# A change to a kernel

A Trainium2 kernel in Tile for eight cores. Each change is traced through the code before it is run; then its result is given, and at the end why.

## The inputs

From the reference program:

~~~python
kernel_name = 'mk_sandwich_d2_jaxref_r4_b7c72c'
~~~

The reference program's inputs, by name, type and shape, before any split over the cores:

~~~text
L0_attn_x: bfloat16 [8, 512, 512]
L0_ffn_factors: bfloat16 [8, 512, 512]
L0_ffn_bias: bfloat16 [512]
L1_attn_norm_scale: bfloat16 [512]
L1_attn_split_scale: bfloat16 [512]
L1_attn_Wq: bfloat16 [512, 512]
L1_attn_Wk: bfloat16 [128, 512]
L1_attn_Wv: bfloat16 [128, 512]
L1_attn_Wo: bfloat16 [512, 512]
L1_ffn_gate_w: bfloat16 [1408, 512]
L1_ffn_up_w: bfloat16 [1408, 512]
L1_ffn_down_w: bfloat16 [512, 1408]
L1_ffn_gate_s: bfloat16 [1408]
L1_ffn_up_s: bfloat16 [1408]
L1_ffn_down_s: bfloat16 [512]
~~~

## The kernel

This version passes the check below.

~~~python
from concourse import bass, mybir
from concourse.masks import make_identity
F32 = mybir.dt.float32
BF = mybir.dt.bfloat16
ACTF = mybir.ActivationFunctionType
OP = mybir.AluOpType
AX = mybir.AxisListType
ALL = ("core_a", "core_b", "hbm")
EPS = 1e-5
NT = 4
D = 512
def input_shard_spec():
    return {
        "L0_attn_x": (ALL, None, None),
        "L0_ffn_factors": (None, ALL, None),
        "L1_attn_Wq": (ALL, None),
        "L1_attn_Wk": (ALL, None),
        "L1_attn_Wv": (ALL, None),
        "L1_attn_Wo": (None, ALL),
        "L1_ffn_gate_w": (ALL, None),
        "L1_ffn_up_w": (ALL, None),
        "L1_ffn_down_w": (None, ALL),
        "L1_ffn_gate_s": (ALL,),
        "L1_ffn_up_s": (ALL,),
    }
def kernel(tc, ins, outs):
    nc = tc.nc
    V, S, G, T = nc.vector, nc.scalar, nc.gpsimd, nc.tensor
    RG = [list(range(8))]
    out = outs[0]
    ins = {k: v[tuple(slice(None) for _ in v.shape)] for k, v in ins.items()}
    sb_cm = tc.tile_pool(name="sb", bufs=1)
    ps_cm = tc.tile_pool(name="ps", bufs=1, space=bass.MemoryType.PSUM)
    with sb_cm as sb, ps_cm as ps:
        def bank(name, tag, bufs):
            return ps.tile([128, 512], F32, name=name, tag=tag, bufs=bufs)
        def sT_(name):
            return ps.tile([128, 2, 512], F32, name=name, tag="sT", bufs=1)
        def po_(name):
            return bank(name, "po", 2)
        def acc(name):
            return bank(name, "ff", 3)
        def ch(name):
            return bank(name, "ch", 1)
        def tp(name):
            return ps.tile([128, 4, 128], BF, name=name, tag="ch", bufs=1)
        def ptile(name, shape, dt=F32, bufs=1, tag=None):
            return sb.tile(shape, dt, name=name, tag=tag or name, bufs=bufs)
        S.preload_act_table_set("natural_log_exp_and_others")
        xt = ptile("xt", [128, NT, D], BF)
        for t in range(NT):
            nc.sync.dma_start(out=xt[:, t, :], in_=ins["L0_attn_x"][0, t * 128:(t + 1) * 128, :])
        fac = ptile("fac", [128, 4, D], BF)
        for a in range(4):
            nc.sync.dma_start(out=fac[:, a, :], in_=ins["L0_ffn_factors"][2 * a:2 * a + 2].rearrange("b d e -> (b d) e"))
        vec = ptile("vec", [128, 128], BF)
        aw = ptile("aw", [128, D], BF)
        wo = ptile("wo", [128, 4, 64], BF)
        gn0 = ptile("gn0", [128, D], BF)
        gn1 = ptile("gn1", [128, D], BF)
        un0 = ptile("un0", [128, D], BF)
        un1 = ptile("un1", [128, D], BF)
        dn = ptile("dn", [128, 4, 176], BF)
        bb = ptile("bb", [128, D], BF)
        warm = ptile("warm", [128, D], BF)
        V.memset(warm[:], 0.0)
        ident = ptile("ident", [128, 128], BF)
        make_identity(nc, ident[:])
        epst = ptile("epst", [128, 1])
        V.memset(epst[:], EPS)
        avg = ptile("avg", [128, 128], BF)
        V.memset(avg[:], 1.0 / D)
        G.memset(vec[:], 0.0)
        nhalf = ptile("nhalf", [128, 1])
        G.memset(nhalf[:], -0.5)
        nc.sync.dma_start(out=vec[0:4, :], in_=ins["L1_attn_norm_scale"].rearrange("(a b) -> a b", b=128))
        nc.sync.dma_start(out=vec[4:8, :], in_=ins["L1_attn_split_scale"].rearrange("(a b) -> a b", b=128))
        nc.sync.dma_start(out=aw[0:64, :], in_=ins["L1_attn_Wq"][:, :])
        nc.sync.dma_start(out=aw[64:80, :], in_=ins["L1_attn_Wk"][:, :])
        nc.sync.dma_start(out=aw[80:96, :], in_=ins["L1_attn_Wv"][:, :])
        nc.sync.dma_start(out=vec[8:12, :], in_=ins["L1_ffn_down_s"].rearrange("(a b) -> a b", b=128))
        for i, nm in enumerate(("L1_ffn_gate_s", "L1_ffn_up_s")):
            nc.sync.dma_start(out=vec[12 + 2 * i:13 + 2 * i, :], in_=ins[nm][0:128].unsqueeze(0))
            nc.sync.dma_start(out=vec[13 + 2 * i:14 + 2 * i, 0:48], in_=ins[nm][128:176].unsqueeze(0))
        nc.sync.dma_start(out=bb[:], in_=ins["L0_ffn_bias"].unsqueeze(0).broadcast_to((128, D)))
        nc.sync.dma_start(out=wo[:], in_=ins["L1_attn_Wo"].rearrange("(b p) h -> p b h", p=128))
        nc.sync.dma_start(out=gn0[:], in_=ins["L1_ffn_gate_w"][0:128, :])
        nc.sync.dma_start(out=gn1[0:48, :], in_=ins["L1_ffn_gate_w"][128:176, :])
        nc.sync.dma_start(out=un0[:], in_=ins["L1_ffn_up_w"][0:128, :])
        nc.sync.dma_start(out=un1[0:48, :], in_=ins["L1_ffn_up_w"][128:176, :])
        nc.sync.dma_start(out=dn[:], in_=ins["L1_ffn_down_w"].rearrange("(b p) i -> p b i", p=128))
        F8 = ptile("F8", [128, 4, D], BF)
        A8 = ptile("A8", [128, 8, 4, 96], BF)
        WO8 = ptile("WO8", [128, 4, D], BF)
        GU8 = ptile("GU8", [128, 8, 4, 352], BF)
        D8 = ptile("D8", [128, 8, D], BF)
        DR8 = ptile("DR8", [128, 3, D], BF)
        OB = [ptile(f"OB{t}", [128, 8, D], BF) for t in range(NT)]
        coll = tc.collective(
            replica_groups=RG, sems=10,
            shared_outs=[F8[:], A8[:], WO8[:], GU8[:], D8[:], DR8[:]] + [o[:] for o in OB])
        cc = coll.__enter__()
        def bcast(dst, src, pat, k, sizes=None):
            inc = cc.remote_dma_broadcast_einops(dst, src, remote_sem=cc.sems[k], repeat=pat, sizes=sizes)
            cc.wait_inc(cc.sems[k], inc, acquire=[dst])
        def run(gens):
            live = [[t0, i, g] for i, (t0, g) in enumerate(gens)]
            while live:
                live.sort(key=lambda e: (e[0], e[1]))
                e = live[0]
                try:
                    e[0] += next(e[2])
                except StopIteration:
                    live.remove(e)
        def low(gen, off):
            while True:
                with tc.high_priority(offset=-off):
                    try:
                        d = next(gen)
                    except StopIteration:
                        return
                yield d
        def small(name, w=1, bufs=4):
            return sb.tile([128, w], F32, name=name, tag=name, bufs=bufs)
        def bn(src, name):
            st = sb.tile([128, 6], F32, name="st", tag="st", bufs=4)
            V.bn_stats(st[:], src)
            mv = small("mv_" + name, 2)
            V.bn_aggr(mv[:], st[:])
            return mv
        def pow_rstd(v, scale, name):
            a = small("pa_" + name)
            G.tensor_scalar(a[:], v, scale, EPS, OP.mult, OP.add)
            r = small("pr_" + name)
            G.tensor_tensor(r[:], a[:], nhalf[:], OP.pow)
            return r
        def act_pow(v, scale, bias, p, name):
            a = small("la_" + name)
            S.activation(a[:], v, ACTF.Ln, scale=scale, bias=bias)
            r = small("lr_" + name)
            S.activation(r[:], a[:], ACTF.Exp, scale=p)
            return r
        def center_evac(p, rows, dst, scale):
            tmp = sb.tile([128, D], BF, name="cev", tag="cev", bufs=2)
            sm = small("cevs")
            S.activation(tmp[0:rows, :], p[0:rows, :], ACTF.Copy, scale=scale, accum_out=sm[0:rows, :])
            mn = small("cevm")
            V.tensor_scalar(mn[0:rows, :], sm[0:rows, :], 1.0 / D, None, OP.mult)
            V.tensor_scalar(dst, tmp[0:rows, :], mn[0:rows, :], None, OP.subtract)
        def keep_warm(n, w=512):
            pz = po_("warmp")
            for _ in range(n):
                T.matmul(pz[:, 0:w], lhsT=warm[:, 0:128], rhs=warm[:, 0:w], start=True, stop=True)
        keep_warm(9)
        sel = ptile("sel", [128, 64], BF)
        h = ptile("h", [128, NT, D], BF)
        Sp = [(po_ if i < 2 else acc)(f"S{i}") for i in range(4)]
        hT = ptile("hT", [128, 4, 512], BF)
        m0, r0 = [], []
        def ln0(t):
            V.tensor_scalar(h[:, t, :], xt[:, t, :], m0[t][:, 0:1], r0[t][:], OP.subtract, OP.mult)
            for i in range(4):
                T.matmul(Sp[i][:], lhsT=h[:, t, i * 128:(i + 1) * 128], rhs=h[:, t, :], start=(t == 0), stop=(t == NT - 1))
        for t in range(NT):
            mv = bn(xt[:, t, :], "x")
            m0.append(mv)
            r0.append(act_pow(mv[:, 1:2], 1.0, epst[:], -0.5, "x"))
            if t == 0:
                V.tensor_tensor(sel[:], ident[:, 0:64], ident[:, 64:128], OP.add)
            if t >= 1:
                ln0(t - 1)
        ln0(NT - 1)
        def gen_F():
            pF = po_("pF")
            for a in range(4):
                T.matmul(pF[0:64, :], lhsT=sel[:], rhs=fac[:, a, :], start=(a == 0), stop=(a == 3))
            yield 1.0
            Fm = ptile("Fm", [64, D], BF)
            center_evac(pF, 64, Fm[:], 8.0 ** -0.5)
            bcast(F8[:], Fm[:], "R (k j) e -> S (R j) k e", 0, {"j": 16})
            yield 0.1
        vT = ptile("vT", [128, 16])
        nsT = ptile("nsT", [128, 4])
        Am0 = ptile("Am0", [128, 4, 96], BF)
        Am = ptile("Am", [128, 4, 96], BF)
        WT = ptile("WT", [128, 4, 512], BF)
        V1 = ptile("V1", [128, 4, 2, 65], BF)
        G.memset(V1[:, :, :, 64:65], 1.0)
        AQ = ptile("AQ", [128, 4, 4, 2, 64], BF)
        AK = ptile("AK", [128, 4, 8, 16], BF)
        def hTt(t, eng):
            p = tp("hTp")
            for j in range(4):
                T.transpose(p[:, j, :], h[:, t, j * 128:(j + 1) * 128], ident[:])
            (V.tensor_copy if eng == "v" else S.copy)(hT[:, :, t * 128:(t + 1) * 128], p[:])
        pws = []
        def gen_soft(i):
            nm = small("nmax")
            V.tensor_reduce(nm[:], Sp[i][:], axis=AX.X, op=OP.max, negate=True)
            yield 0.8
            P = sb.tile([128, D], BF, name="P", tag="P", bufs=4)
            Z = small("Z0")
            S.activation(P[:], Sp[i][:], ACTF.Exp, bias=nm[:], accum_out=Z[:])
            yield 0.8
            rz = small("rz0")
            V.reciprocal(rz[:], Z[:])
            dz = sb.tile([128, 128], BF, name="dz", tag="dz", bufs=4)
            V.tensor_scalar(dz[:], ident[:], rz[:], None, OP.mult)
            yield 0.4
            if i == 0:
                pws.append(sT_("pw01"))
            pw = pws[0][:, i, :] if i < 2 else acc("pw")[:]
            for j in range(4):
                T.matmul(pw[:, j * 128:(j + 1) * 128], lhsT=P[:, j * 128:(j + 1) * 128], rhs=dz[:], start=True, stop=True)
            yield 0.6
            (S.copy if i % 2 == 0 else V.tensor_copy)(WT[:, :, i * 128:(i + 1) * 128], pw.rearrange("p (j c) -> p j c", j=4))
        def gen_hT():
            for t in range(NT):
                hTt(t, "v")
                yield 1.0
        def gen_A():
            vp = tp("vp")
            T.transpose(vp[:, 0, :], vec[:], ident[:])
            yield 0.4
            V.tensor_copy(vT[:], vp[:, 0, 0:16])
            V.tensor_tensor(nsT[:], vT[:, 0:4], vT[:, 4:8], OP.mult)
            pA = ch("pA")
            pAv = pA[:, 0:384].rearrange("p (k o) -> p k o", k=4)
            for k in range(4):
                T.matmul(pAv[:, k, :], lhsT=aw[0:96, k * 128:(k + 1) * 128], rhs=ident[0:96, 0:96], start=True, stop=True)
            yield 0.8
            V.tensor_tensor(Am0[:], pAv, nsT[:].unsqueeze(2).broadcast_to((128, 4, 96)), OP.mult)
            yield 0.8
            pC = ch("pC")
            for k in range(4):
                T.matmul(pC[:, 0:96], lhsT=avg[:], rhs=Am0[:, k, :], start=(k == 0), stop=(k == 3))
            yield 0.6
            V.tensor_tensor(Am[:], Am0[:], pC[:, 0:96].unsqueeze(1).broadcast_to((128, 4, 96)), OP.subtract)
            bcast(A8[:].rearrange("p r k o -> p r (k o)"), Am[:].rearrange("p k o -> p (k o)"), "R p f -> S p R f", 1)
            yield 0.1
        def gen_bias():
            bs = small("bs")
            S.activation(bb[:], bb[:], ACTF.Copy, accum_out=bs[:])
            bm = small("bm")
            G.tensor_scalar(bm[:], bs[:], 1.0 / D, None, OP.mult)
            G.tensor_scalar(bb[:], bb[:], bm[:], None, OP.subtract)
            yield 0.1
        def gen_AQ():
            for k in range(4):
                G.tensor_copy(AQ[:, k], A8[:, :, k, 0:64].rearrange("p (g m) o -> p m g o", g=2))
                G.tensor_copy(AK[:, k], A8[:, :, k, 64:80])
                yield 0.8
        for i in range(4):
            for _ in gen_soft(i):
                pass
        run([(0, gen_F()), (0.4, gen_hT()), (1.0, gen_A()), (6.0, gen_bias())])
        def gen_wo():
            pW = po_("pW")
            for b in range(4):
                T.matmul(pW[0:64, b * 128:(b + 1) * 128], lhsT=wo[:, b, :], rhs=ident[:], start=True, stop=True)
            yield 0.6
            Wom = ptile("Wom", [64, D], BF)
            center_evac(pW, 64, Wom[:], 1.0)
            bcast(WO8[:], Wom[:], "R (k j) e -> S (R j) k e", 2, {"j": 16})
            yield 0.1
        GR = ptile("GR", [128, 4, 2, 3, 8, 16], BF)
        def gen_gu():
            dg = [ptile(f"dgg{i}", [128, 128], BF) for i in range(4)]
            for i in range(4):
                G.tensor_scalar(dg[i][:], ident[:], vT[:, 12 + i:13 + i], None, OP.mult)
            yield 1.0
            GUm = ptile("GUm", [128, 4, 352], BF)
            for k in range(4):
                pg = po_("pg")
                ks = slice(k * 128, (k + 1) * 128)
                T.matmul(pg[:, 0:128], lhsT=gn0[:, ks], rhs=dg[0][:], start=True, stop=True)
                T.matmul(pg[:, 176:304], lhsT=un0[:, ks], rhs=dg[2][:], start=True, stop=True)
                T.matmul(pg[:, 128:176], lhsT=gn1[0:48, ks], rhs=dg[1][0:48, 0:48], start=True, stop=True)
                T.matmul(pg[:, 304:352], lhsT=un1[0:48, ks], rhs=dg[3][0:48, 0:48], start=True, stop=True)
                yield 0.5
                S.copy(GUm[:, k, :], pg[:, 0:352])
                yield 0.7
            bcast(GU8[:].rearrange("p r k o -> p r (k o)"), GUm[:].rearrange("p k o -> p (k o)"), "R p f -> S p R f", 3)
            yield 0.1
        def gen_d():
            dd = [ptile(f"dds{i}", [128, 128], BF) for i in range(4)]
            for i in range(4):
                G.tensor_scalar(dd[i][:], ident[:], vT[:, 8 + i:9 + i], 0.5, OP.mult, OP.mult)
            yield 1.0
            Dm = ptile("Dm", [128, D], BF)
            Drm = ptile("Drm", [48, D], BF)
            for half, (rows, dst) in enumerate(((128, Dm), (48, Drm))):
                pd = po_("pd")
                for b in range(4):
                    T.matmul(pd[0:rows, b * 128:(b + 1) * 128], lhsT=dn[:, b, half * 128:half * 128 + rows], rhs=dd[b][:], start=True, stop=True)
                yield 0.5
                center_evac(pd, rows, dst[:], 1.0)
                yield 0.7
            bcast(D8[:], Dm[:], "R p f -> S p R f", 4)
            bcast(DR8[:], Drm[:], "R (k j) e -> S (R j) k e", 5, {"j": 16})
            yield 0.1
        def gen_gr():
            for k in range(4):
                for u in range(2):
                    c0 = u * 176 + 128
                    G.tensor_copy(GR[:, k, u], GU8[:, :, k, c0:c0 + 48].rearrange("p r (j c) -> p j r c", j=3))
                    yield 0.5
        x1 = ptile("x1", [128, NT, D], BF)
        x2 = ptile("x2", [128, NT, D], BF)
        hin = ptile("hin", [128, NT, D], BF)
        h2T = ptile("h2T", [128, 4, 512], BF)
        qT = ptile("qT", [128, 4, 512], BF)
        kT = ptile("kT", [128, 512], BF)
        negM, s1 = [None] * NT, [None] * NT
        def ssq(src, bias, name):
            j = sb.tile([128, D], BF, name="junk", tag="junk", bufs=3)
            q = small("ssq_" + name)
            if bias is None:
                S.activation(j[:], src, ACTF.Square, accum_out=q[:])
            else:
                S.activation(j[:], src, ACTF.Square, bias=bias, accum_out=q[:])
            return q
        def transpose4(dst, views, eng):
            p = tp("trp")
            for k in range(4):
                T.transpose(p[:, k, :], views[k], ident[:])
            if eng == "v":
                V.tensor_copy(dst, p[:])
            else:
                S.copy(dst, p[:])
        def perm(ap):
            return ap.rearrange("p (k r j) -> p r k j", k=4, j=16)
        def unperm(ap):
            return ap.rearrange("p (r k j) -> p r k j", k=4, j=16)
        pos, first = {}, {}
        def att(s, tb):
            ss = slice(s * 128, (s + 1) * 128)
            if tb == 0:
                pos[s] = [po_(f"po{g}") for g in range(2)]
            pp = sT_("sT")
            for g in range(2):
                lo = g * 64
                T.matmul(pp[:, g, :], lhsT=kT[lo:lo + 64, tb * 128:(tb + 1) * 128], rhs=qT[lo:lo + 64, :, ss], start=True, stop=True)
            pe = sb.tile([128, 2, 4, 128], BF, name="pe", tag="pe", bufs=4)
            S.activation(pe[:].rearrange("p g m s -> p g (m s)"), pp[:], ACTF.Exp, scale=0.125)
            for g in range(2):
                for m in range(4):
                    im = T.matmul(pos[s][g][:, m * 65:(m + 1) * 65], lhsT=pe[:, g, m, :], rhs=V1[:, tb, g, :], start=(tb == 0 and m == 0), stop=(tb == 3 and m == 3))
                    if tb == 0 and m == 0:
                        first[s, g] = im
                    elif tb == 0:
                        tc.add_manual_dep(im.ins, first[s, g].ins.name, mybir.DependencyInfo(mybir.DependencyClass.NoSync, mybir.DependencyReason.DATA), reason="bank start")
            yield 0.0
        def att_early(s):
            for tb in range(3):
                for _ in att(s, tb):
                    pass
                yield 3.0
        def phase_a(t):
            ts = slice(t * 128, (t + 1) * 128)
            pc = acc("ctx")
            for j in range(4):
                T.matmul(pc[:], lhsT=hT[:, j, ts], rhs=WT[:, j, :], start=(j == 0), stop=(j == 3))
            yield 1.2
            mv = bn(pc[:], "c")
            yield 0.8
            r = act_pow(mv[:, 1:2], 1.0, epst[:], -0.5, "c")
            yield 0.7
            sh = ptile(f"sh{t}", [128, 1])
            V.tensor_scalar(sh[:], mv[:, 0:1], r[:], -1.0, OP.mult, OP.mult)
            nM = ptile(f"nM{t}", [128, 1])
            V.tensor_tensor(nM[:], sh[:], m0[t][:, 0:1], OP.subtract)
            V.scalar_tensor_tensor(x1[:, t, :], pc[:], r[:], xt[:, t, :], OP.mult, OP.add)
            s1[t] = sh
            negM[t] = nM
            yield 0.8
            q1 = ssq(x1[:, t, :], nM[:], "x1")
            h1T = sb.tile([128, 4, 128], BF, name="h1T", tag="h1T", bufs=2)
            h1 = sb.tile([128, D], BF, name="h1", tag="h1", bufs=2)
            V.tensor_scalar(perm(h1[:]), unperm(x1[:, t, :]), nM[:], None, OP.add)
            yield 0.4
            transpose4(h1T[:], [h1[:, k * 128:(k + 1) * 128] for k in range(4)], "v")
            yield 0.9
            sd = act_pow(q1[:], 1.0 / D, epst[:], 0.5, "s")
            e1 = small("e1")
            G.tensor_scalar(e1[:], q1[:], EPS / D, EPS * EPS, OP.mult, OP.add)
            pf = acc("ffn0")
            for k in range(4):
                T.matmul(pf[:], lhsT=h1T[:, k, :], rhs=F8[:, k, :], start=(k == 0), stop=False)
            yield 0.4
            dv = sb.tile([128, 128], BF, name="dv", tag="dv", bufs=2)
            V.tensor_scalar(dv[:], ident[:], sd[:], None, OP.mult)
            T.matmul(pf[:], lhsT=dv[:], rhs=bb[:], start=False, stop=True)
            yield 0.9
            q = ssq(pf[:], None, "f")
            r = act_pow(q[:], 1.0 / D, e1[:], -0.5, "f")
            yield 1.4
            V.scalar_tensor_tensor(x2[:, t, :], pf[:], r[:], x1[:, t, :], OP.mult, OP.add)
            yield 0.8
            q = ssq(x2[:, t, :], nM[:], "x2")
            ln = small("ln", 2)
            S.activation(ln[:, 0:1], q[:], ACTF.Ln, scale=1.0 / D)
            S.activation(ln[:, 1:2], q[:], ACTF.Ln, scale=1.0 / D, bias=epst[:])
            su = small("su", 2)
            S.activation(su[:], ln[:], ACTF.Exp, scale=0.5)
            yield 1.4
            dn2 = small("dn2", 2)
            V.scalar_tensor_tensor(dn2[:, 0:1], su[:, 1:2], 1e-8, su[:, 0:1], OP.mult, OP.add)
            rc = small("rc", 2)
            V.reciprocal(rc[:, 0:1], dn2[:, 0:1])
            h2 = sb.tile([128, D], BF, name="h2", tag="h2", bufs=2)
            V.tensor_scalar(h2[:], x2[:, t, :], rc[:, 0:1], None, OP.mult)
            S.activation(rc[:, 1:2], ln[:, 1:2], ACTF.Exp, scale=-0.5)
            G.tensor_scalar(hin[:, t, :], x2[:, t, :], nM[:], rc[:, 1:2], OP.add, OP.mult)
            yield 0.6
            transpose4(h2T[:, :, ts], [h2[:, k * 128:(k + 1) * 128] for k in range(4)], "v")
            yield 0.8
            pkq = sT_("pkq")
            pk, pq = pkq[:, 0, :], pkq[:, 1, :]
            for k in range(4):
                T.matmul(pk[:, 0:128], lhsT=AK[:, k].rearrange("p r o -> p (r o)"), rhs=h2T[:, k, ts], start=(k == 0), stop=(k == 3))
            for k in range(4):
                T.matmul(pk[:, 128:256], lhsT=h2T[:, k, ts], rhs=A8[:, :, k, 80:96], start=(k == 0), stop=(k == 3))
            for m in range(4):
                for k in range(4):
                    T.matmul(pq[:, m * 128:(m + 1) * 128], lhsT=AQ[:, k, m].rearrange("p g o -> p (g o)"), rhs=h2T[:, k, ts], start=(k == 0), stop=(k == 3))
            S.copy(kT[:, ts], pk[:, 0:128])
            S.copy(V1[:, t, :, 0:64], pk[:, 128:256].rearrange("p (g d) -> p g d", g=2))
            S.copy(qT[:, :, ts], pq[:].rearrange("p (m s) -> p m s", m=4))
        run([(3.0 * t, phase_a(t)) for t in range(NT)] + [(12.5, att_early(0)), (0.5, gen_AQ()), (1.0, low(gen_wo(), 120)), (3.0, low(gen_gu(), 120)), (9.0, low(gen_d(), 60)), (14.0, low(gen_gr(), 60))])
        zTs, x3ss = [None] * NT, [None] * NT
        def chain(s):
            ss = slice(s * 128, (s + 1) * 128)
            po = pos[s]
            on = sb.tile([128, D], BF, name="on", tag="on", bufs=2)
            for g in range(2):
                pov = po[g][:, 0:260].rearrange("p (m d) -> p m d", m=4)
                rz = small("rz1", 4)
                V.reciprocal(rz[:], pov[:, :, 64])
                V.tensor_tensor(on[:].rearrange("p (k r j) -> p r k j", k=4, j=16)[:, g * 4:(g + 1) * 4], pov[:, :, 0:64].rearrange("p m (k j) -> p m k j", j=16), rz[:].unsqueeze(2).unsqueeze(3).broadcast_to((128, 4, 4, 16)), OP.mult)
            onv = on[:].rearrange("p (k c) -> p k c", k=4)
            yield 1.2
            oT = sb.tile([128, 4, 128], BF, name="oT", tag="oT", bufs=2)
            transpose4(oT[:], [onv[:, k] for k in range(4)], "v")
            yield 0.8
            py = ch("py")
            T.matmul(py[:], lhsT=ident[:], rhs=hin[:, s, :], start=True, stop=False)
            for k in range(4):
                T.matmul(py[:], lhsT=oT[:, k, :], rhs=WO8[:, k, :], start=False, stop=(k == 3))
            yield 1.4
            q = ssq(py[:], None, "y")
            r = pow_rstd(q[:], 1.0 / D, "y")
            yield 1.6
            x3 = sb.tile([128, D], BF, name="x3", tag="x3", bufs=2)
            V.scalar_tensor_tensor(x3[:], py[:], r[:], x2[:, s, :], OP.mult, OP.add)
            yield 0.8
            q = ssq(x3[:], negM[s][:], "x3")
            r = pow_rstd(q[:], 1.0 / D, "x3")
            yield 1.6
            z = sb.tile([128, D], BF, name="z", tag="z", bufs=3)
            V.tensor_scalar(z[:], x3[:], negM[s][:], r[:], OP.add, OP.mult)
            x3s = sb.tile([128, D], BF, name="x3s", tag="x3s", bufs=2)
            x3ss[s] = x3s
            G.tensor_scalar(x3s[:], x3[:], s1[s][:], None, OP.add)
            yield 0.4
            zT = sb.tile([128, 4, 128], BF, name="zT", tag="zT", bufs=3)
            transpose4(zT[:], [z[:, k * 128:(k + 1) * 128] for k in range(4)], "v")
            yield 0.8
            zTs[s] = zT
        def ffn(s):
            ss = slice(s * 128, (s + 1) * 128)
            zT, x3s = zTs[s], x3ss[s]
            hd = sb.tile([128, 11, 128], BF, name="hd", tag="hd", bufs=2)
            for n0 in range(0, 11, 2):
                nn = min(2, 11 - n0)
                w = nn * 128
                pgu = acc("pgu")
                for u in range(2):
                    for n in range(n0, n0 + nn):
                        for k in range(4):
                            if n < 8:
                                lw = GU8[:, n, k, u * 176:u * 176 + 128]
                            else:
                                lw = GR[:, k, u, n - 8].rearrange("p r c -> p (r c)")
                            o = u * 256 + (n - n0) * 128
                            T.matmul(pgu[:, o:o + 128], lhsT=lw, rhs=zT[:, k, :], start=(k == 0), stop=(k == 3))
                th = sb.tile([128, 256], BF, name="th", tag="th", bufs=3)
                S.activation(th[:, 0:w], pgu[:, 0:w], ACTF.Tanh, scale=0.5)
                a = sb.tile([128, 256], BF, name="a", tag="a", bufs=3)
                V.scalar_tensor_tensor(a[:, 0:w], th[:, 0:w], 1.0, pgu[:, 256:256 + w], OP.add, OP.mult)
                V.tensor_tensor(hd[:, n0:n0 + nn, :], pgu[:, 0:w].rearrange("p (n s) -> p n s", s=128), a[:, 0:w].rearrange("p (n s) -> p n s", s=128), OP.mult)
                yield 0.1
            pz = acc("pz")
            for n in range(11):
                T.matmul(pz[:], lhsT=hd[:, n, :], rhs=(D8[:, n, :] if n < 8 else DR8[:, n - 8, :]), start=(n == 0), stop=(n == 10))
            yield 3.0
            q = ssq(pz[:], None, "z")
            r = pow_rstd(q[:], 1.0 / D, "z")
            yield 1.6
            ob = sb.tile([128, D], BF, name="ob", tag="ob", bufs=2)
            V.scalar_tensor_tensor(ob[:], pz[:], r[:], x3s[:], OP.mult, OP.add)
            yield 0.8
            bcast(OB[s][:], ob[:], "R p f -> S p R f", 6 + s)
            nc.sync.dma_start(out=out[:, ss, :].rearrange("r p f -> p r f"), in_=OB[s][:])
        def drain(g):
            for _ in g:
                pass
        drain(att(0, 3))
        drain(chain(0))
        for s in range(NT):
            if s + 1 < NT:
                for tb in range(4):
                    drain(att(s + 1, tb))
                drain(chain(s + 1))
            drain(ffn(s))
        coll.__exit__(None, None, None)
~~~

## The check

Each version is built for the chip and then run in the instruction-level simulator with its race detector on. The run must end, and the outputs must be finite and agree with the reference within bounds. A version can fail by a data race, a semaphore race, a deadlock, NaN or inf, wrong values, a read of memory that it has not written, or a refusal by the build. The simulator fills memory that was never written with NaN and refuses most reads of bytes that still belong to an earlier tile. Tile gives a tile its slot at its first write; tiles of one tag take their slots in the order in which the code first writes them, while other ready work may be reordered; a deadlock over slots is found when the kernel is built.

## Change 1, to the kernel above

~~~diff
--- before.py
+++ after.py
@@ -415,17 +415,17 @@
             yield 0.6
             transpose4(h2T[:, :, ts], [h2[:, k * 128:(k + 1) * 128] for k in range(4)], "v")
             yield 0.8
-            pkq = sT_("pkq")
-            pk, pq = pkq[:, 0, :], pkq[:, 1, :]
+            pk = ch("pk")
             for k in range(4):
                 T.matmul(pk[:, 0:128], lhsT=AK[:, k].rearrange("p r o -> p (r o)"), rhs=h2T[:, k, ts], start=(k == 0), stop=(k == 3))
             for k in range(4):
                 T.matmul(pk[:, 128:256], lhsT=h2T[:, k, ts], rhs=A8[:, :, k, 80:96], start=(k == 0), stop=(k == 3))
+            S.copy(kT[:, ts], pk[:, 0:128])
+            S.copy(V1[:, t, :, 0:64], pk[:, 128:256].rearrange("p (g d) -> p g d", g=2))
+            pq = acc("pq")
             for m in range(4):
                 for k in range(4):
                     T.matmul(pq[:, m * 128:(m + 1) * 128], lhsT=AQ[:, k, m].rearrange("p g o -> p (g o)"), rhs=h2T[:, k, ts], start=(k == 0), stop=(k == 3))
-            S.copy(kT[:, ts], pk[:, 0:128])
-            S.copy(V1[:, t, :, 0:64], pk[:, 128:256].rearrange("p (g d) -> p g d", g=2))
             S.copy(qT[:, :, ts], pq[:].rearrange("p (m s) -> p m s", m=4))
         run([(3.0 * t, phase_a(t)) for t in range(NT)] + [(12.5, att_early(0)), (0.5, gen_AQ()), (1.0, low(gen_wo(), 120)), (3.0, low(gen_gu(), 120)), (9.0, low(gen_d(), 60)), (14.0, low(gen_gr(), 60))])
         zTs, x3ss = [None] * NT, [None] * NT
@@ -457,13 +457,13 @@
             q = ssq(x3[:], negM[s][:], "x3")
             r = pow_rstd(q[:], 1.0 / D, "x3")
             yield 1.6
-            z = sb.tile([128, D], BF, name="z", tag="z", bufs=3)
+            z = sb.tile([128, D], BF, name="z", tag="z", bufs=4)
             V.tensor_scalar(z[:], x3[:], negM[s][:], r[:], OP.add, OP.mult)
             x3s = sb.tile([128, D], BF, name="x3s", tag="x3s", bufs=2)
             x3ss[s] = x3s
             G.tensor_scalar(x3s[:], x3[:], s1[s][:], None, OP.add)
             yield 0.4
-            zT = sb.tile([128, 4, 128], BF, name="zT", tag="zT", bufs=3)
+            zT = sb.tile([128, 4, 128], BF, name="zT", tag="zT", bufs=4)
             transpose4(zT[:], [z[:, k * 128:(k + 1) * 128] for k in range(4)], "v")
             yield 0.8
             zTs[s] = zT
@@ -507,10 +507,11 @@
                 pass
         drain(att(0, 3))
         drain(chain(0))
-        for s in range(NT):
-            if s + 1 < NT:
+        for s in range(1, NT + 2):
+            if s < NT:
                 for tb in range(4):
-                    drain(att(s + 1, tb))
-                drain(chain(s + 1))
-            drain(ffn(s))
+                    drain(att(s, tb))
+                drain(chain(s))
+            if s >= 2:
+                drain(ffn(s - 2))
         coll.__exit__(None, None, None)
~~~

### Trace

1. Hunks, in order.
- Hunk 1 (`phase_a`): `pkq = sT_("pkq")`, a two-bank tile of tag `sT` (bufs 1), goes. `pk = ch("pk")` takes the one bank of tag `ch`, and `pq = acc("pq")` takes one of three banks of tag `ff`. The copies to `kT` and `V1` move ahead of the `pq` matmuls.
- Hunk 2 (`chain`): `z` and `zT` go from 3 to 4 bufs. `x3s` stays at 2.
- Hunk 3 (main loop): `s` runs 1..5, with att and chain of `s` while `s < 4`, then `ffn(s - 2)` from `s = 2`.

2. PSUM total. The tags are `sT` 1×2 banks, `po` 2, `ff` 3 and `ch` 1, which makes 8. No tag grows. `pk` is [128, 512] F32, one bank, and so is `pq`. The `ch` tag also holds `tp` tiles, [128, 4, 128] BF at 1 KiB, so its slot is already sized to a bank by `py`.

3. Can `pk` on the single `ch` slot block itself? Cumulative yields of `phase_a(t)` put the second `transpose4` at 3t+10.3 and the `pk` step at 3t+11.1. `transpose4` writes `trp` and evacuates it with `V.tensor_copy(dst, p[:])` in the same step, with no yield between. `pk` is written by eight matmuls and read by `S.copy(kT...)` and `S.copy(V1...)` in its own step. Every user of `ch` is therefore finished in code order before the next one's first write. In `gen_A`, `vp`, `pA` and `pC` do span yields, but that `run` is over. No cycle arises here.

4. Can `pq` on `ff` block? `ctx` is written at 3t and last read at 3t+2.7. `ffn0` is written at 3t+4.8 and last read at 3t+7.5. `pq` lives only at 3t+11.1. The order of first writes is ctx0 0, ctx1 3, ffn0_0 4.8, ctx2 6, ffn0_1 7.8, ctx3 9, ffn0_2 10.8, pq0 11.1, ffn0_3 13.8, pq1 14.1, pq2 17.1, pq3 20.1.
With three slots, each tile finds one free if those three or more places back have ended:
- ffn0_1 at 7.8: ctx1 ended 5.7.
- ctx3 at 9: ffn0_0 ended 7.5.
- pq0 at 11.1: ffn0_1 ended 10.5.
- ffn0_3 at 13.8: ctx3 ended 11.7.
- pq1 at 14.1: ffn0_2 ended 13.5.
- pq3 needs pq1, or an earlier tile.
All releases precede in the code.

5. Accumulation in the new banks. The Trainium skill's PSUM page says a `first_mm` matmul clears the bits of the whole 2 KiB bank on the quadrants written, so two groups open at once in a bank on the same quadrants that both use `first_mm` spoil each other. In `pk` the group on columns 0:128 ends at k=3 before the group on 128:256 starts. Finished data survive, as only bits are cleared. In `pq` the four `m` groups are likewise in sequence, and `pq` now shares no tile with `pk`. All operands (`AK`, `AQ`, `A8`, `h2T`) are the ones the old lines used, and `AK[:, k]` is written by `gen_AQ` from 0.5 on, long before 11.1. ScalarE may read PSUM, so the copies are legal.

6. Do the moved copies still precede their readers? `att_early(0)` does tb=0 at 12.5, tb=1 at 15.5 and tb=2 at 18.5. `kT`, `V1` and `qT` for t=0, 1, 2 are written at 11.1, 14.1 and 17.1. `att(0, 3)` follows the `run`, after t=3 at 20.1. Each read has its write before it. With `pkq` gone, `sT` serves only `pp` from here, read by one Exp each.

7. Loop by hand. Before the loop: att(0,3), chain(0).
- s=1: att(1), chain(1), no ffn.
- s=2: att(2), chain(2), ffn(0).
- s=3: att(3), chain(3), ffn(1).
- s=4: ffn(2). s=5: ffn(3).
Every chain and ffn runs once, and `zTs[s]` and `x3ss[s]` are set before ffn(s). `po` needs two banks per `pos[s]`, and chain(s-1), which frees them, precedes att(s, 0). Outputs and semaphores 6..9 are each used once, by `6 + s` inside ffn.

8. Lifetimes across the longer skew. zT(0) lives until ffn(0), while zT(1) and zT(2) are written; four slots hold all four tiles. `negM` and `s1` have their own tags. But `x3s` has two slots: x3s(0) is read by `ob` at the end of ffn(0), and x3s(2) is first written in chain(2), ahead of it in code. Is that a deadlock?

9. x3s(2) must wait for ob(0). For a cycle, something in ffn(0) would have to wait on x3s(2) or on a tile ordered behind it.
- ffn(0) reads zT(0), weights and x3s(0), all made earlier.
- Its tags are `hd`, `th`, `a`, `ff`, `ssq_z`, `pa_z`, `pr_z`, `ob` (none written by chain) and `junk`. The `junk` tiles of chain(2) come from `ssq(py[:]...)` and `ssq(x3[:]...)`, which do not need x3s(2).
- x3s(2) is read only by ffn(2). The x3(2) it holds is needed by no later tile, since x3(3) takes the slot of x3(1), freed by x3s(1).
On GpSimd, the `pow_rstd` of z0 stands behind x3s(2) in code, but it is ready work of other tags and may be issued first. Order within a tag is fixed, and they share none. So x3s(2) comes after ob(0), and likewise x3s(3) after ob(1): ffn(1) needs nothing from x3s(3), and x3s(2) needs nothing from it. The wait is real but acyclic, and the slot's release covers the earlier reader, so no stale bytes are read.

10. SBUF space, since `z` and `zT` add 1,024 bytes each. Per partition:
- Inputs and constants through `avg`: 18,048.
- Shared tiles F8 to OB: 80,896, giving 98,944.
- sel, h, hT, Fm, Am0, Am, WT, V1 (padded to 1,056), AQ, AK, Wom, GR, dg, GUm, dd, Dm, Drm: 35,232, giving 134,176.
- x1, x2, hin, h2T, qT, kT: 21,504, giving 155,680.
- cev, P, dz, junk, pe, h1T, h1, dv, h2, on, oT: 29,184, giving 184,864.
- x3 2,048, z 4,096, x3s 2,048, zT 4,096, hd 5,632, th and a 3,072, ob 2,048: giving 207,904.
- Small tiles padded to 32 bytes: about 5,024.
The total is about 212,928. The skill's SBUF page gives 224 − 16 ≈ 208 KiB, which is 212,992. The sum fits with 64 bytes left, so a small unseen reservation by the builder would refuse it. No printed line shows one.

11. Weighing. The code shows no race, as all ordering of the changed tiles is through tile tracking, and no index or value error. Two doubts remain. One is the SBUF margin of 64 bytes, a refusal at build if anything else is reserved. The other is the `x3s` slot wait, which would be a build-time deadlock only if the scheduler could not pass a blocked write. The riskiest access is the write of x3s(2) into the slot of x3s(0). It is closed by `V.scalar_tensor_tensor(ob[:], pz[:], r[:], x3s[:], ...)` of ffn(0), which depends on nothing behind it. The forecast is a pass, held with moderate confidence.

Verdict before the run: it passes the check (chance of passing: 56 in 100).

### Result

The version was refused by the build.

~~~text
ValueError: Not enough space for pool "sb" with 207.9375 kb per partition, max_allocated=0 in MemoryType.SB. There was 207.8740234375 kb per partition left
Pool allocated at kernel.py:39
~~~

## Trying a fix

Step 10 found it: 207.9375 kb is its 212,928 bytes for pool "sb"; 207.8740234375 kb left is 212,863. Raising `z` and `zT` set it off. At least 65 bytes must go; the skew keeps three `zT` and `x3s` alive, and `z` dies in its chain, so three slots fit each.

~~~diff
--- before.py
+++ after.py
@@ -458,11 +458,11 @@
             r = pow_rstd(q[:], 1.0 / D, "x3")
             yield 1.6
-            z = sb.tile([128, D], BF, name="z", tag="z", bufs=4)
+            z = sb.tile([128, D], BF, name="z", tag="z", bufs=3)
             V.tensor_scalar(z[:], x3[:], negM[s][:], r[:], OP.add, OP.mult)
-            x3s = sb.tile([128, D], BF, name="x3s", tag="x3s", bufs=2)
+            x3s = sb.tile([128, D], BF, name="x3s", tag="x3s", bufs=3)
             x3ss[s] = x3s
             G.tensor_scalar(x3s[:], x3[:], s1[s][:], None, OP.add)
             yield 0.4
-            zT = sb.tile([128, 4, 128], BF, name="zT", tag="zT", bufs=4)
+            zT = sb.tile([128, 4, 128], BF, name="zT", tag="zT", bufs=3)
             transpose4(zT[:], [z[:, k * 128:(k + 1) * 128] for k in range(4)], "v")
             yield 0.8
~~~

Two slots of 1,024 bytes go and one comes, so the pool needs 211,904 bytes, 959 below what was left. `zT(3)` reuses the slot of `zT(0)`, whose last reader in ffn(0) precedes chain(3) in code; `x3s(3)` follows `ob(0)` likewise. The third `x3s` slot also removes the wait on later code that step 9 weighed. A fault in the moved PSUM tiles, hidden by the refusal, remains possible but none is visible. Chance of passing: 88 in 100.

The patched version passed the check.

The run confirms that the refusal is gone and that the hidden PSUM moves and skewed loop also pass; the version was not run on a chip. The patch cures the overflow but gives up both fourth slots, so `zT(3)` now waits for ffn(0) to finish with `zT(0)`. The third `x3s` slot is not needed for space, and no run tested it alone. `z` could be trimmed further, as each is last read in its own chain.

## Why change 1 failed

The build enforces this rule: in an SBUF pool each tag costs its `bufs` times its largest tile, padded to a multiple of 32 bytes per partition, and the sum must fit in what is left. The kernel before the change asked for 210,880 bytes and had 1,983 to spare, so either extra slot of 1,024 bytes would have fitted, but not both. The Trainium skill's SBUF page rounds its limit, 129 bytes above the real one. What holds those bytes is not printed.

On a chip. The build refuses this version, so no program exists and nothing reaches a chip.

The trace in hindsight. Step 10 made the right sum and compared it with the wrong limit: "The sum fits with 64 bytes left". It took the skill's "≈ 208 KiB" as exactly 212,992 and closed on "No printed line shows one", which is the absence of a line and not evidence of room.

Before the run, the approximation sign against a 64-byte margin, and a sum showing that the change had spent 2,048 bytes, should have made a build refusal the leading forecast. Step 11 named that doubt and still ranked it below a pass.

The argument of step 9 that the `x3s` wait is acyclic stands on the code. The patched version has three `x3s` slots, so its run does not test that wait. In step 4 the tile three places before pq3 is ffn0_3, which ended at 16.5, and not pq1; this changes nothing.

To carry over. When a change raises `bufs` in a nearly full SBUF pool, add up the pool in bytes and treat the skill's ≈208 KiB as approximate: a sum within a few hundred bytes of it cannot be counted on to fit. Ask too which of the deepened tags really needs the extra slot.
